# Recommendation tower: embedding lookups, pairwise dot products and a three-layer MLP

A Trainium2 kernel in raw Bass, and a series of changes to it. Each change is traced through the code, then its result is given.

The kernel handles 2048 samples in eight blocks of 256, each block in two halves of 128. GpSimd gathers rows for 17 fields, and the tensor engine transposes them through `ps_t`; nine small tables are looked up by one-hot matmuls into `ps_o`, and the scalar engine places both kinds in `emb`. Gram matmuls give all pairwise products, which go through the DRAM `scratch` to be re-read as `x`; three dense layers follow, the first two with operands split into FP32r high and low parts. The layers of block i − 1 run inside the loop body of block i, while the sync engine loads indices and dense features ahead; the weights are loaded at start-up. Cross-engine order is kept by counting semaphores, most of them awaited at counts that grow with the block number, and two-deep PSUM and one-hot buffers are reused once their counts show that they were read.

## The inputs

The reference program's inputs, by name, type and shape:

~~~text
r_dense_features: float32 [2048, 128]
ids: int32 [2048, 26]
tbl_0: float32 [1250, 128]
tbl_1: float32 [125000, 128]
tbl_2: float32 [12500, 128]
tbl_3: float32 [1000, 128]
tbl_4: float32 [12500, 128]
tbl_5: float32 [12500, 128]
tbl_6: float32 [12500, 128]
tbl_7: float32 [1000, 128]
tbl_8: float32 [1250, 128]
tbl_9: float32 [1000, 128]
tbl_10: float32 [1000, 128]
tbl_11: float32 [1000, 128]
tbl_12: float32 [12500, 128]
tbl_13: float32 [1000, 128]
tbl_14: float32 [1250, 128]
tbl_15: float32 [1000, 128]
tbl_16: float32 [12500, 128]
tbl_17: float32 [1000, 128]
tbl_18: float32 [12500, 128]
tbl_19: float32 [12500, 128]
tbl_20: float32 [1250, 128]
tbl_21: float32 [1000, 128]
tbl_22: float32 [1000, 128]
tbl_23: float32 [12500, 128]
tbl_24: float32 [1000, 128]
tbl_25: float32 [1000, 128]
W_top1: float32 [607, 512]
b_top1: float32 [512]
W_top2: float32 [512, 256]
b_top2: float32 [256]
W_top3: float32 [256, 1]
~~~

## The kernel

This version passes the check below.

~~~python
from contextlib import ExitStack
import concourse.bass as bass
import numpy as np
from concourse import mybir
BATCH, FIELDS, DIM = 2048, 26, 128
FEATURES = FIELDS + 1
SMALL_ROWS = 1000
ONEHOT = [3, 7, 9, 10, 11, 13, 15, 17, 21]
GATHER = [f for f in range(FIELDS) if f not in ONEHOT]
SLOTS = [0] + [1 + f for f in GATHER] + [1 + f for f in ONEHOT]
HALF = 128
BLOCK = 2 * HALF
BLOCKS = BATCH // BLOCK
SHIFTS = FEATURES // 2
PAIR_F = 9
PAIR_CHUNKS = FEATURES // PAIR_F
PAIR_ROWS = PAIR_F * SHIFTS
N1, N2 = 512, 256
def build_tower(nc, dense_t, gather_ids, onehot_ids, tables, small_tables, row_numbers,
                identity, w1_pairs, w1_dense, b1, w2, b2, w3, out):
    f32, f32r, i32 = mybir.dt.float32, mybir.dt.float32r, mybir.dt.int32
    ALU, ACT = mybir.AluOpType, mybir.ActivationFunctionType
    NG, NO = len(GATHER), len(ONEHOT)
    GROUP = 4
    GROUPS = [(s, min(GROUP, NG - s)) for s in range(0, NG, GROUP)]
    NGR = len(GROUPS)
    TCHUNKS = 8
    TPART = SMALL_ROWS // TCHUNKS
    UNITS = [range(k, min(k + 2, NO)) for k in range(0, NO, 2)]
    NU = len(UNITS)
    QUADS, QROWS = 4, 32
    BANK_ROWS = QROWS // 2
    WRAP = FEATURES + SHIFTS
    TB = BLOCK // QUADS
    XCHUNKS = PAIR_CHUNKS + 1
    K1, K2 = N1 // 128, N2 // 128
    scratch = nc.dram_tensor("interaction_scratch", (FEATURES, WRAP, QUADS, TB), f32,
                             kind="Internal").ap()
    ctx = ExitStack()
    with ctx:
        def sb(name, shape, dt=f32):
            return ctx.enter_context(nc.sbuf_tensor(name, shape, dt))
        def sem(name):
            return ctx.enter_context(nc.semaphore(name))
        ident = sb("ident", [128, 128])
        rownum = sb("rownum", [TPART, TCHUNKS])
        idx = [sb(f"idx{h}", [128, NG], i32) for h in range(2)]
        oh_ids = sb("oh_ids", [TPART, NO, BLOCK], i32)
        rows = [sb(f"rows{h}", [128, NG, DIM]) for h in range(2)]
        EW = HALF * FEATURES
        emb = [sb(f"emb{h}", [128, EW + 32 - FEATURES]) for h in range(2)]
        tbl = [sb(f"tbl_{p}", [TPART, NO, TCHUNKS, DIM], f32r) for p in ("hi", "lo")]
        onehot = [sb(f"onehot{s}", [TPART, TCHUNKS, BLOCK], f32r) for s in range(2)]
        dense = sb("dense", [128, BLOCK])
        inter = sb("inter", [128, WRAP, TB])
        x = sb("x", [128, XCHUNKS, BLOCK])
        xr = [sb(f"x_{p}", [128, XCHUNKS, BLOCK], f32r) for p in ("hi", "lo")]
        w1r = [sb(f"w1_{p}", [128, XCHUNKS, N1], f32r) for p in ("hi", "lo")]
        w2r = [sb(f"w2_{p}", [128, K1, N2], f32r) for p in ("hi", "lo")]
        w3s = sb("w3s", [128, K2])
        b1s = sb("b1s", [128, K1])
        b2s = sb("b2s", [128, K2])
        h1 = sb("h1", [128, K1, BLOCK])
        h1r = [sb(f"h1_{p}", [128, K1, BLOCK], f32r) for p in ("hi", "lo")]
        h2 = sb("h2", [128, K2, BLOCK])
        stage = [t[:, :, :].rearrange("p c b -> p (c b)") for t in (x, h1)]
        ycol = sb("ycol", [128, 2 * BLOCKS])
        yrow = sb("yrow", [2 * BLOCKS, 128])
        def pb(name):
            return ctx.enter_context(nc.psum_tensor(name, [128, 512], f32))
        ps_t = [pb(f"ps_t{b}") for b in range(2)]
        ps_o = [pb(f"ps_o{b}") for b in range(2)]
        ps_g = [pb(f"ps_g{b}") for b in range(2)]
        ps_m = [pb(f"ps_m{b}") for b in range(2)]
        last_l1 = [p[:, 0:BLOCK] for p in (ps_m[0], ps_o[0], ps_o[1], ps_t[0])]
        last_l2 = [p[:, 0:BLOCK] for p in ps_g]
        consts_loaded = sem("consts_loaded")
        stage_loaded = [sem(f"stage_loaded{s}") for s in range(2)]
        idx_loaded = [sem(f"idx_loaded{h}") for h in range(2)]
        oh_ids_loaded = sem("oh_ids_loaded")
        dense_loaded = sem("dense_loaded")
        gathered = [[sem(f"gathered{h}_{g}") for g in range(NGR)] for h in range(2)]
        stage_split = sem("stage_split")
        onehot_ready = sem("onehot_ready")
        onehot_used = sem("onehot_used")
        onehot_placed = sem("onehot_placed")
        dense_placed = sem("dense_placed")
        transposed = sem("transposed")
        rows_placed = sem("rows_placed")
        gram_done = sem("gram_done")
        gram_copied = sem("gram_copied")
        inter_stored = sem("inter_stored")
        x_loaded = [sem(f"x_loaded{c}") for c in range(XCHUNKS)]
        stage_hi = sem("stage_hi")
        w1_dense_added = sem("w1_dense_added")
        x_hi = sem("x_hi")
        h1_hi = sem("h1_hi")
        x_split = sem("x_split")
        l1_done = sem("l1_done")
        h1_ready = sem("h1_ready")
        h1_split = sem("h1_split")
        l2_done = sem("l2_done")
        h2_ready = sem("h2_ready")
        l3_done = sem("l3_done")
        y_copied = sem("y_copied")
        y_turned = sem("y_turned")
        y_row = sem("y_row")
        pool_step, sp_step, dve_step = sem("pool_step"), sem("sp_step"), sem("dve_step")
        out_stored = sem("out_stored")
        def wait(eng, s, value):
            if not isinstance(value, int) or value > 0:
                eng.wait_ge(s, value)
        items = [(small_tables[k].rearrange("(p c) d -> p (c d)", c=TCHUNKS), TPART, TCHUNKS * DIM)
                 for k in range(NO)]
        items += [(w1_pairs[:, 0:2, :].rearrange("p c n -> p (c n)"), PAIR_ROWS, 2 * N1),
                  (w1_pairs[:, 2, :], PAIR_ROWS, N1),
                  (w1_dense.rearrange("p c n -> p (c n)"), 128, 2 * N1),
                  (w2.rearrange("p c n -> p (c n)"), 128, K1 * N2)]
        DENSE_ITEM = NO + 2
        def split_of(n):
            if n < NO:
                parts = [t[:, n, :, :].rearrange("p c d -> p (c d)") for t in tbl]
            elif n == NO:
                parts = [t[0:PAIR_ROWS, 0:2, :].rearrange("p c n -> p (c n)") for t in w1r]
            elif n == NO + 1:
                parts = [t[0:PAIR_ROWS, 2, :] for t in w1r]
            elif n == DENSE_ITEM:
                parts = [t[:, PAIR_CHUNKS, :] for t in w1r]
            else:
                parts = [t[:, :, :].rearrange("p c n -> p (c n)") for t in w2r]
            return (N1 if n in (NO + 1, DENSE_ITEM) else 1024, *parts)
        block = ctx.enter_context(nc.Block())
        @block.sync
        def _(sp):
            def load_idx(i, h):
                sp.dma_start(idx[h][:, :], gather_ids[2 * i + h]).then_inc(idx_loaded[h], 16)
            def load_oh_ids(i):
                src = onehot_ids[i]
                sp.dma_start(oh_ids[:, :, :].rearrange("p k b -> p (k b)"),
                             src.to_broadcast([TPART, NO * BLOCK])).then_inc(oh_ids_loaded, 16)
            def load_dense(i):
                sp.dma_start(dense[:, :], dense_t[i]).then_inc(dense_loaded, 16)
            def load_stage(n):
                src, r, w = items[n]
                if n >= 2:
                    sp.wait_ge(stage_split, n - 1)
                sp.dma_start(stage[n % 2][0:r, 0:w], src).then_inc(stage_loaded[n % 2], 16)
            def next_idx(i, h):
                sp.wait_ge(transposed, NGR * (2 * i + h + 1))
                sp.sem_inc(sp_step, 1)
                load_idx(i + 1, h)
            def next_dense(i):
                sp.wait_ge(dense_placed, 2 * (i + 1))
                sp.sem_inc(sp_step, 1)
                load_dense(i + 1)
            def next_oh_ids(i):
                sp.wait_ge(onehot_ready, NO * (i + 1))
                sp.sem_inc(sp_step, 1)
                load_oh_ids(i + 1)
            def next_block_loads(i):
                next_dense(i)
                next_idx(i, 0)
                next_oh_ids(i)
                next_idx(i, 1)
            def turn_interactions(i):
                wait(sp, x_split, XCHUNKS * i)
                sp.sem_inc(sp_step, 1)
                sp.dma_start(x[:, PAIR_CHUNKS, :], dense_t[i]).then_inc(x_loaded[PAIR_CHUNKS], 16)
                sp.wait_ge(gram_copied, 8 * (i + 1))
                sp.sem_inc(sp_step, 1)
                for j in range(QUADS):
                    sp.dma_start(scratch[:, :, j, :], inter[QROWS * j:QROWS * j + FEATURES, :, :]
                                 ).then_inc(inter_stored, 16)
                sp.wait_ge(inter_stored, 16 * QUADS * (i + 1))
                for c in range(PAIR_CHUNKS):
                    src = bass.AP(tensor=scratch.tensor,
                                  offset=(PAIR_F * c * (WRAP + 1) + 1) * BLOCK,
                                  ap=[[(WRAP + 1) * BLOCK, PAIR_F], [BLOCK, SHIFTS], [1, BLOCK]])
                    sp.dma_start(x[0:PAIR_ROWS, c, :], src).then_inc(x_loaded[c], 16)
            load_idx(0, 0)
            load_idx(0, 1)
            sp.dma_start(rownum[:, :], row_numbers).then_inc(consts_loaded, 16)
            load_oh_ids(0)
            load_stage(0)
            load_stage(1)
            load_dense(0)
            for dst, src in ((ident, identity), (w3s, w3), (b1s, b1), (b2s, b2)):
                sp.dma_start(dst[:, :], src).then_inc(consts_loaded, 16)
            for n in range(2, len(items)):
                if n == NO:
                    next_dense(0)
                    next_idx(0, 0)
                if n == NO + 1:
                    next_oh_ids(0)
                load_stage(n)
            next_idx(0, 1)
            sp.wait_ge(stage_split, len(items))
            turn_interactions(0)
            with sp.Fori(1, BLOCKS - 1) as i:
                next_block_loads(i)
                turn_interactions(i)
            turn_interactions(BLOCKS - 1)
            sp.wait_ge(y_row, 1)
            sp.dma_start(out, yrow[:, :]).then_inc(out_stored, 16)
            sp.wait_ge(out_stored, 16)
        @block.gpsimd
        def _(pool):
            def gather_half(i, h):
                pool.wait_ge(idx_loaded[h], 16 * (i + 1))
                for g, (s, n) in enumerate(GROUPS):
                    wait(pool, transposed, 2 * NGR * (i - 1) + NGR * h + g + 1)
                    pool.sem_inc(pool_step, 1)
                    for k in range(s, s + n):
                        pool.indirect_dma_start(
                            rows[h][:, k, :], None, tables[k],
                            bass.IndirectOffsetOnAxis(ap=idx[h][:, k:k + 1], axis=0),
                        ).then_inc(gathered[h][g], 16)
            gather_half(0, 0)
            gather_half(0, 1)
            with pool.Fori(1, BLOCKS) as i:
                gather_half(i, 0)
                gather_half(i, 1)
        @block.tensor
        def _(pe):
            def onehot_lookups(i, fields):
                for k in fields:
                    u = k // 2
                    if isinstance(i, int) and i == 0:
                        pe.wait_ge(stage_split, k + 1)
                    pe.wait_ge(onehot_ready, NO * i + k + 1)
                    if k % 2 == 0:
                        wait(pe, onehot_placed, 2 * (NU * i + (u - 1 if u else 0)))
                    o = ps_o[u % 2][:, BLOCK * (k % 2):BLOCK * (k % 2 + 1)]
                    for c in range(TCHUNKS):
                        for p in range(2):
                            mm = pe.matmul(o, tbl[p][:, k, c, :], onehot[k % 2][:, c, :],
                                           start=(c + p == 0), stop=(c == TCHUNKS - 1 and p == 1))
                    mm.then_inc(onehot_used, 1)
            def transposes(i, h, g):
                s, n = GROUPS[g]
                q = NGR * h + g
                pe.wait_ge(gathered[h][g], 16 * n * (i + 1))
                wait(pe, rows_placed, 2 * NGR * i + q - 1)
                for k in range(n):
                    mm = pe.transpose(ps_t[q % 2][:, 128 * k:128 * (k + 1)], rows[h][:, s + k, :],
                                      ident[:, :])
                mm.then_inc(transposed, 1)
            def grams(i, h, q):
                if q == 0:
                    pe.wait_ge(rows_placed, 2 * NGR * i + NGR * (h + 1))
                    pe.wait_ge(onehot_placed, 2 * NU * (i + 1))
                    pe.wait_ge(dense_placed, 2 * (i + 1))
                wait(pe, gram_copied, 2 * (4 * i + 2 * h + q - 1))
                for u in range(BANK_ROWS):
                    for j in range(QUADS):
                        a = (QROWS * j + BANK_ROWS * q + u) * FEATURES
                        mm = pe.matmul(
                            ps_g[q][QROWS * j:QROWS * (j + 1), FEATURES * u:FEATURES * (u + 1)],
                            emb[h][:, a:a + QROWS], emb[h][:, a:a + FEATURES],
                            start=True, stop=True, tile_position=(0, QROWS * j))
                mm.then_inc(gram_done, 1)
            def split_products(o, w, v, chunks, n, ready=None):
                terms = [(c, a, b) for c in chunks for a, b in ((0, 0), (0, 1), (1, 0))]
                for m, (c, a, b) in enumerate(terms):
                    if ready and (a, b) == (0, 0):
                        pe.wait_ge(*ready(c))
                    r = PAIR_ROWS if w is w1r and c < PAIR_CHUNKS else 128
                    mm = pe.matmul(o, w[a][0:r, c, 128 * n:128 * (n + 1)], v[b][0:r, c, :],
                                   start=(m == 0), stop=(m == len(terms) - 1))
                return mm
            def layer1(m, n):
                if n == 0:
                    wait(pe, h2_ready, K2 * m)
                if n == 2:
                    wait(pe, y_copied, m)
                o = ps_m[n // 2][:, BLOCK * (n % 2):BLOCK * (n % 2 + 1)]
                order = (PAIR_CHUNKS, *range(PAIR_CHUNKS))
                split_products(o, w1r, xr, order, n,
                               (lambda c: (x_split, XCHUNKS * m + order.index(c) + 1)) if n == 0 else None
                               ).then_inc(l1_done, 1)
            def layer2(m, n):
                if n == 0:
                    pe.wait_ge(h1_split, K1 * (m + 1))
                o = ps_m[0][:, BLOCK * n:BLOCK * (n + 1)]
                split_products(o, w2r, h1r, range(K1), n).then_inc(l2_done, 1)
            def layer3(m):
                pe.wait_ge(h2_ready, K2 * (m + 1))
                for t in range(2):
                    for c in range(K2):
                        mm = pe.matmul(ps_m[1][:, t:t + 1], h2[:, c, 128 * t:128 * (t + 1)],
                                       w3s[:, c:c + 1], start=(c == 0), stop=(c == K2 - 1))
                mm.then_inc(l3_done, 1)
            def last_layers(m):
                pe.wait_ge(h2_ready, K2 * m)
                pe.wait_ge(rows_placed, 2 * NGR * (m + 1))
                pe.wait_ge(onehot_placed, 2 * NU * (m + 1))
                for k, c in enumerate((PAIR_CHUNKS, *range(PAIR_CHUNKS))):
                    pe.wait_ge(x_split, XCHUNKS * m + k + 1)
                    r = PAIR_ROWS if c < PAIR_CHUNKS else 128
                    for n in range(K1):
                        for a, b in ((0, 0), (0, 1), (1, 0)):
                            mm = pe.matmul(last_l1[n], w1r[a][0:r, c, 128 * n:128 * (n + 1)],
                                           xr[b][0:r, c, :], start=(k + a + b == 0),
                                           stop=(k == XCHUNKS - 1 and a == 1))
                        if k == XCHUNKS - 1:
                            mm.then_inc(l1_done, 1)
                for c in range(K1):
                    pe.wait_ge(h1_split, K1 * m + c + 1)
                    if c == 0:
                        pe.wait_ge(gram_copied, 8 * (m + 1))
                    for n in range(K2):
                        for a, b in ((0, 0), (0, 1), (1, 0)):
                            mm = pe.matmul(last_l2[n], w2r[a][:, c, 128 * n:128 * (n + 1)],
                                           h1r[b][:, c, :], start=(c + a + b == 0),
                                           stop=(c == K1 - 1 and a == 1))
                        if c == K1 - 1:
                            mm.then_inc(l2_done, 1)
            def body(i, first=False, last=False):
                if first:
                    onehot_lookups(i, UNITS[0])
                for u in range(1, NU):
                    transposes(i, 0, u - 1)
                    onehot_lookups(i, UNITS[u])
                for g in range(NU - 1, NGR):
                    transposes(i, 0, g)
                if first:
                    grams(i, 0, 0)
                    for g in range(NGR):
                        transposes(i, 1, g)
                    grams(i, 0, 1)
                    onehot_lookups(i + 1, UNITS[0][:1])
                    grams(i, 1, 0)
                    onehot_lookups(i + 1, UNITS[0][1:])
                    grams(i, 1, 1)
                    return
                layer1(i - 1, 0)
                grams(i, 0, 0)
                layer1(i - 1, 1)
                transposes(i, 1, 0)
                transposes(i, 1, 1)
                grams(i, 0, 1)
                layer1(i - 1, 2)
                if last:
                    for g in range(2, NGR):
                        transposes(i, 1, g)
                    layer1(i - 1, 3)
                    grams(i, 1, 0)
                    grams(i, 1, 1)
                    layer2(i - 1, 0)
                    layer2(i - 1, 1)
                    layer3(i - 1)
                    return
                transposes(i, 1, 2)
                layer1(i - 1, 3)
                for g in range(3, NGR - 1):
                    transposes(i, 1, g)
                layer2(i - 1, 0)
                transposes(i, 1, NGR - 1)
                onehot_lookups(i + 1, UNITS[0][:1])
                grams(i, 1, 0)
                layer2(i - 1, 1)
                grams(i, 1, 1)
                onehot_lookups(i + 1, UNITS[0][1:])
                layer3(i - 1)
            pe.wait_ge(consts_loaded, 16 * 5)
            body(0, first=True)
            pe.wait_ge(stage_split, len(items))
            with pe.Fori(1, BLOCKS - 1) as i:
                body(i)
            body(BLOCKS - 1, last=True)
            last_layers(BLOCKS - 1)
            pe.wait_ge(y_copied, BLOCKS - 1)
            layer3(BLOCKS - 1)
            pe.wait_ge(y_copied, BLOCKS)
            pe.transpose(ps_t[0][0:2 * BLOCKS, 0:128], ycol[:, :], ident[:, :]).then_inc(y_turned, 1)
        @block.scalar
        def _(act):
            def split_hi(n):
                w, hi, lo = split_of(n)
                if n == DENSE_ITEM:
                    act.wait_ge(w1_dense_added, 1)
                act.wait_ge(stage_loaded[n % 2], 16 * (n // 2 + 1))
                nc.scalar.activation(hi, stage[n % 2][0:items[n][1], 0:w], ACT.Copy
                                     ).then_inc(stage_hi, 1)
            def emb_view(h):
                return emb[h][:, 0:EW].rearrange("d (r f) -> d r f", f=FEATURES)
            def place_onehot(i, u):
                if u == 0:
                    wait(act, gram_done, 4 * i)
                n = len(UNITS[u])
                act.wait_ge(onehot_used, NO * i + 2 * u + n)
                f = 1 + NG + 2 * u
                for h in range(2):
                    src = ps_o[u % 2][:, 0:BLOCK * n].rearrange(
                        "d (k j h t) -> d k j h t", k=n, h=2, t=QROWS)[:, :, :, h, :]
                    dst = emb_view(h)[:, :, f:f + n].rearrange("d (j t) k -> d k j t", t=QROWS)
                    nc.scalar.activation(dst, src, ACT.Copy).then_inc(onehot_placed, 1)
            def place_rows(i, h, g):
                if g == 0:
                    wait(act, gram_done, 4 * (i - 1) + 2 * (h + 1))
                s, n = GROUPS[g]
                q = NGR * h + g
                act.wait_ge(transposed, 2 * NGR * i + q + 1)
                src = ps_t[q % 2][:, 0:128 * n].rearrange("d (k r) -> d r k", r=128)
                nc.scalar.activation(emb_view(h)[:, :, 1 + s:1 + s + n], src, ACT.Copy
                                     ).then_inc(rows_placed, 1)
            def copy_grams(i, h, q):
                if h == 0 and q == 0:
                    wait(act, inter_stored, 16 * QUADS * i)
                act.wait_ge(gram_done, 4 * i + 2 * h + q + 1)
                src = ps_g[q][:, 0:BANK_ROWS * FEATURES].rearrange("p (t g) -> p g t", g=FEATURES)
                t = QROWS * h + BANK_ROWS * q
                nc.scalar.activation(inter[:, 0:FEATURES, t:t + BANK_ROWS], src, ACT.Copy
                                     ).then_inc(gram_copied, 1)
                nc.scalar.activation(inter[:, FEATURES:WRAP, t:t + BANK_ROWS], src[:, 0:SHIFTS, :],
                                     ACT.Copy).then_inc(gram_copied, 1)
            def relu1(m, bank):
                if bank == 0:
                    wait(act, h1_split, K1 * m)
                act.wait_ge(l1_done, K1 * m + 2 * bank + 2)
                for n in (2 * bank, 2 * bank + 1):
                    nc.scalar.activation(h1[:, n, :], ps_m[bank][:, BLOCK * (n % 2):BLOCK * (n % 2 + 1)],
                                         ACT.Relu, bias=b1s[:, n:n + 1]).then_inc(h1_ready, 1)
            def relu2(m):
                wait(act, l3_done, m)
                act.wait_ge(l2_done, K2 * (m + 1))
                for n in range(K2):
                    nc.scalar.activation(h2[:, n, :], ps_m[0][:, BLOCK * n:BLOCK * (n + 1)],
                                         ACT.Relu, bias=b2s[:, n:n + 1]).then_inc(h2_ready, 1)
            def body(i, first=False, last=False):
                if first:
                    for k in (*UNITS[0], *UNITS[1]):
                        split_hi(k)
                place_onehot(i, 0)
                for u in range(1, NU):
                    place_rows(i, 0, u - 1)
                    if first and u + 1 < NU:
                        for k in UNITS[u + 1]:
                            split_hi(k)
                    place_onehot(i, u)
                for g in range(NU - 1, NGR):
                    place_rows(i, 0, g)
                if first:
                    for n in range(NO, len(items)):
                        split_hi(n)
                    copy_grams(i, 0, 0)
                    for g in range(NGR):
                        place_rows(i, 1, g)
                    copy_grams(i, 0, 1)
                    copy_grams(i, 1, 0)
                    copy_grams(i, 1, 1)
                    return
                copy_grams(i, 0, 0)
                relu1(i - 1, 0)
                place_rows(i, 1, 0)
                place_rows(i, 1, 1)
                copy_grams(i, 0, 1)
                for g in range(2, NGR):
                    place_rows(i, 1, g)
                    if g == 2 and not last:
                        relu1(i - 1, 1)
                if last:
                    relu1(i - 1, 1)
                copy_grams(i, 1, 0)
                if not last:
                    relu2(i - 1)
                copy_grams(i, 1, 1)
                if last:
                    relu2(i - 1)
            def last_relus(m):
                act.wait_ge(h1_split, K1 * m)
                for n in range(K1):
                    act.wait_ge(l1_done, K1 * m + n + 1)
                    nc.scalar.activation(h1[:, n, :], last_l1[n], ACT.Relu, bias=b1s[:, n:n + 1]
                                         ).then_inc(h1_ready, 1)
                act.wait_ge(l3_done, m)
                for n in range(K2):
                    act.wait_ge(l2_done, K2 * m + n + 1)
                    nc.scalar.activation(h2[:, n, :], last_l2[n], ACT.Relu, bias=b2s[:, n:n + 1]
                                         ).then_inc(h2_ready, 1)
            act.wait_ge(consts_loaded, 16 * 5)
            body(0, first=True)
            with act.Fori(1, BLOCKS - 1) as i:
                body(i)
            body(BLOCKS - 1, last=True)
            last_relus(BLOCKS - 1)
        @block.vector
        def _(dve):
            def split_lo(n):
                r = items[n][1]
                w, hi, lo = split_of(n)
                s = stage[n % 2]
                if n == DENSE_ITEM:
                    dve.wait_ge(stage_loaded[n % 2], 16 * (n // 2 + 1))
                    nc.vector.tensor_tensor(s[:, 0:N1], s[:, 0:N1], s[:, N1:2 * N1], ALU.add
                                            ).then_inc(w1_dense_added, 1)
                dve.wait_ge(stage_hi, n + 1)
                nc.vector.tensor_tensor(lo, s[0:r, 0:w], hi.bitcast(f32), ALU.subtract
                                        ).then_inc(stage_split, 1)
            def make_onehot(i, k):
                if k == 0:
                    dve.wait_ge(oh_ids_loaded, 16 * (i + 1))
                wait(dve, onehot_used, NO * i + (k - 1 if k else 0))
                for c in range(TCHUNKS):
                    op = nc.vector.tensor_scalar(onehot[k % 2][:, c, :], oh_ids[:, k, :],
                                                 rownum[:, c:c + 1], None, ALU.is_equal)
                op.then_inc(onehot_ready, 1)
            def place_dense(i):
                dve.wait_ge(dense_loaded, 16 * (i + 1))
                wait(dve, gram_done, 4 * i)
                for h in range(2):
                    src = dense[:, :].rearrange("d (j h t) -> d j h t", h=2, t=QROWS)[:, :, h, :]
                    dst = emb[h][:, 0:EW].rearrange("d (j t f) -> d j t f", t=QROWS, f=FEATURES)
                    nc.vector.tensor_copy(dst[:, :, :, 0], src).then_inc(dense_placed, 1)
            def split_x(m, c):
                k = (c + 1) % XCHUNKS
                if k == 0:
                    wait(dve, l1_done, K1 * m)
                r = 128 if c == PAIR_CHUNKS else PAIR_ROWS
                dve.wait_ge(x_loaded[c], 16 * (m + 1))
                nc.vector.tensor_copy(xr[0][0:r, c, :], x[0:r, c, :]).then_inc(x_hi, 1)
                dve.wait_ge(x_hi, XCHUNKS * m + k + 1)
                nc.vector.tensor_tensor(xr[1][0:r, c, :], x[0:r, c, :],
                                        xr[0][0:r, c, :].bitcast(f32), ALU.subtract
                                        ).then_inc(x_split, 1)
            def split_h1(m):
                wait(dve, l2_done, K2 * m)
                for n in range(K1):
                    dve.wait_ge(h1_ready, K1 * m + n + 1)
                    nc.vector.tensor_copy(h1r[0][:, n, :], h1[:, n, :]).then_inc(h1_hi, 1)
                    dve.wait_ge(h1_hi, K1 * m + n + 1)
                    nc.vector.tensor_tensor(h1r[1][:, n, :], h1[:, n, :],
                                            h1r[0][:, n, :].bitcast(f32), ALU.subtract
                                            ).then_inc(h1_split, 1)
            def copy_y(m):
                dve.wait_ge(l3_done, m + 1)
                dve.sem_inc(dve_step, 1)
                nc.vector.tensor_copy(ycol[:, bass.ds(2 * m, 2)], ps_m[1][:, 0:2]
                                      ).then_inc(y_copied, 1)
            dve.wait_ge(consts_loaded, 16 * 5)
            for h in range(2):
                nc.vector.memset(emb[h][:, EW:], 0.0)
            place_dense(0)
            for k in range(NO):
                split_lo(k)
                make_onehot(0, k)
            for k in range(2):
                make_onehot(1, k)
            for n in range(NO, len(items)):
                split_lo(n)
            def body(i, last=False):
                for k in range(2, 5):
                    make_onehot(i, k)
                place_dense(i)
                for k in range(5, NO):
                    make_onehot(i, k)
                for c in (PAIR_CHUNKS, *range(PAIR_CHUNKS)):
                    split_x(i - 1, c)
                if not last:
                    make_onehot(i + 1, 0)
                split_h1(i - 1)
                if not last:
                    make_onehot(i + 1, 1)
                    copy_y(i - 1)
            with dve.Fori(1, BLOCKS - 1) as i:
                body(i)
            body(BLOCKS - 1, last=True)
            for c in (PAIR_CHUNKS, *range(PAIR_CHUNKS)):
                split_x(BLOCKS - 1, c)
            copy_y(BLOCKS - 2)
            split_h1(BLOCKS - 1)
            copy_y(BLOCKS - 1)
            dve.wait_ge(y_turned, 1)
            nc.vector.tensor_copy(yrow[:, :], ps_t[0][0:2 * BLOCKS, 0:128]).then_inc(y_row, 1)
def kernel(**inputs):
    import concourse.bacc as bacc
    from concourse.bass_utils import run_bass_kernel_spmd
    a = {k: np.asarray(v) for k, v in inputs.items()}
    ids = a["ids"].reshape(BLOCKS, 4, 2, 32, FIELDS)
    gather_ids = ids[..., GATHER].transpose(0, 2, 1, 3, 4).reshape(2 * BLOCKS, HALF, len(GATHER))
    onehot_ids = a["ids"].reshape(BLOCKS, BLOCK, FIELDS)[..., ONEHOT].transpose(0, 2, 1)
    dense_t = a["r_dense_features"].reshape(BLOCKS, BLOCK, DIM).transpose(0, 2, 1)
    w1 = a["W_top1"]
    row_of, n = {}, DIM
    for f in range(FEATURES):
        for g in range(f + 1, FEATURES):
            row_of[f, g] = n
            n += 1
    order = [row_of[tuple(sorted((SLOTS[f], SLOTS[(f + k) % FEATURES])))]
             for f in range(FEATURES) for k in range(1, SHIFTS + 1)]
    w1_pairs = w1[order].reshape(PAIR_CHUNKS, PAIR_ROWS, N1).transpose(1, 0, 2)
    w1_dense = np.stack([w1[:DIM], w1[n:]], axis=1)
    named = {
        "dense_t": dense_t,
        "gather_ids": gather_ids,
        "onehot_ids": onehot_ids.reshape(BLOCKS, 1, len(ONEHOT) * BLOCK),
        "tables": [a[f"tbl_{f}"] for f in GATHER],
        "small_tables": [a[f"tbl_{f}"] for f in ONEHOT],
        "row_numbers": np.arange(SMALL_ROWS, dtype=np.float32).reshape(SMALL_ROWS // 8, 8),
        "identity": np.eye(128, dtype=np.float32),
        "w1_pairs": w1_pairs,
        "w1_dense": w1_dense,
        "b1": a["b_top1"].reshape(N1 // 128, 128).T,
        "w2": a["W_top2"].reshape(N1 // 128, 128, N2).transpose(1, 0, 2),
        "b2": a["b_top2"].reshape(N2 // 128, 128).T,
        "w3": a["W_top3"].reshape(N2 // 128, 128).T,
    }
    nc = bacc.Bacc("TRN2", target_bir_lowering=False, num_devices=1)
    arrays = {}
    def declare(name, array):
        array = np.ascontiguousarray(array)
        arrays[name] = array
        return nc.dram_tensor(name, array.shape, mybir.dt.from_np(array.dtype), kind="ExternalInput").ap()
    args = {}
    for name, v in named.items():
        args[name] = ([declare(f"{name}_{n}", t) for n, t in enumerate(v)] if isinstance(v, list)
                      else declare(name, v))
    args["out"] = nc.dram_tensor("out", (2 * BLOCKS, HALF), mybir.dt.float32, kind="ExternalOutput").ap()
    build_tower(nc, **args)
    result = run_bass_kernel_spmd(nc, [arrays], core_ids=[0])
    return result.results[0]["out"].reshape(BATCH, 1)
~~~

## The check

Each version is built for the chip and then run in the instruction-level simulator with its race detector on. The run must end, and the outputs must be finite and agree with the reference within bounds. A version can fail by a data race (a PSUM bank conflict among them), a semaphore race, a deadlock, NaN or inf, wrong values, a read of memory that it has not written, or a refusal by the build. The simulator fills memory that was never written with NaN and refuses most reads of bytes that still belong to an earlier tile.

## Change 1, to the kernel above

~~~diff
--- before.py
+++ after.py
@@ -544,30 +544,30 @@
             for k in range(NO):
                 split_lo(k)
                 make_onehot(0, k)
+            place_dense(0)
+            for n in range(NO, len(items)):
+                split_lo(n)
             for k in range(2):
                 make_onehot(1, k)
-            for n in range(NO, len(items)):
-                split_lo(n)
             def body(i, last=False):
                 for k in range(2, 5):
                     make_onehot(i, k)
                 place_dense(i)
+                split_x(i - 1, PAIR_CHUNKS)
                 for k in range(5, NO):
                     make_onehot(i, k)
-                for c in (PAIR_CHUNKS, *range(PAIR_CHUNKS)):
+                for c in range(PAIR_CHUNKS):
                     split_x(i - 1, c)
-                if not last:
-                    make_onehot(i + 1, 0)
                 split_h1(i - 1)
                 if not last:
-                    make_onehot(i + 1, 1)
-                    copy_y(i - 1)
+                    for k in range(2):
+                        make_onehot(i + 1, k)
+                copy_y(i - 1)
             with dve.Fori(1, BLOCKS - 1) as i:
                 body(i)
             body(BLOCKS - 1, last=True)
             for c in (PAIR_CHUNKS, *range(PAIR_CHUNKS)):
                 split_x(BLOCKS - 1, c)
-            copy_y(BLOCKS - 2)
             split_h1(BLOCKS - 1)
             copy_y(BLOCKS - 1)
             dve.wait_ge(y_turned, 1)
~~~

The change adds a `place_dense(0)` call after block 0's one-hots and reorders `split_lo`, `make_onehot`, `split_x` and `copy_y` on the vector engine. Two things are to be checked: whether `copy_y(i - 1)` in the last body waits only on work that can finish by then, and whether `dense_placed` counts match the blocks that `grams` and `next_dense` take them to mean.

In the last body `copy_y(6)` waits for `l3_done` at 7, raised by `layer3(6)`. Ahead of that on the tensor engine stand layer 1 and layer 2 of block 6 and the grams of block 7. They need the `split_x` and `split_h1` calls of block 6 and the one-hots and dense column of block 7, all earlier on the vector engine. No `split_x` of block 7 is needed, so the wait ends.

`place_dense(0)` still stands before the loop over `split_lo(k)`, so the added call is a second one. The first raises `dense_placed` to 2. At `n == NO` the sync engine has waited for `stage_split` at 7 only; `next_dense(0)` finds its 2 and issues `load_dense(1)` into `dense`. The second call follows `make_onehot(0, 8)` and waits for `dense_loaded` at 16, which `load_dense(0)` met. Its `tensor_copy` reads `dense` while block 1's DMA writes it: a data race.

The second call also lifts `dense_placed` to 4, which `grams` and `next_dense(1)` take as block 1 placed. Every later block's count is 2 too high as well, but all of that comes after this read.

Verdict: it fails with a data race.

Result: the version failed with a data race.

~~~text
RaceCondition: Single-core race (core 0)
READ(dense) without proper synchronization with prior op WRITE(dense) that updates dense_loaded to 32, but this READ only waited on dense_loaded >= 16. The prior op is SDMA packets on HWDGE queue of SP (qSPDynamicHW) engines 0,1,2,3,4,5,6,7,8,9,10,11,12,13,14,15 (#18 on engine 0).
Prior Instruction I-79 :  SP DMACopy out=[dt.float32@dense_set:[[256, 128], [1, 256]]] in=[dt.float32@dense_t_set+32768:[[256, 128], [1, 256]]] queue=qSPDynamicHW mode=Copy oob_is_err=True cce_op=AluOpType.bypass single_packet=False ant_dge_precooked=True  update:S[dense_loaded]+=16
Current Instruction I-2676 : DVE TensorCopy wait:S[dense_loaded]>=16 out=[dt.float32@emb0_set:[[3461, 128], [27, 128]]] in=[dt.float32@dense_set:[[256, 128], [64, 4], [1, 32]]]  update:S[dense_placed]++1
~~~

## Change 2, to the kernel above

~~~diff
--- before.py
+++ after.py
@@ -350,17 +350,16 @@
                     layer2(i - 1, 1)
                     layer3(i - 1)
                     return
+                layer1(i - 1, 3)
+                transposes(i, 1, 1)
                 transposes(i, 1, 2)
-                layer1(i - 1, 3)
-                for g in range(3, NGR - 1):
+                grams(i, 0, 1)
+                for g in range(3, NGR):
                     transposes(i, 1, g)
                 layer2(i - 1, 0)
-                transposes(i, 1, NGR - 1)
-                onehot_lookups(i + 1, UNITS[0][:1])
                 grams(i, 1, 0)
                 layer2(i - 1, 1)
                 grams(i, 1, 1)
-                onehot_lookups(i + 1, UNITS[0][1:])
                 layer3(i - 1)
             pe.wait_ge(consts_loaded, 16 * 5)
             body(0, first=True)
@@ -369,7 +368,6 @@
                 body(i)
             body(BLOCKS - 1, last=True)
             last_layers(BLOCKS - 1)
-            pe.wait_ge(y_copied, BLOCKS - 1)
             layer3(BLOCKS - 1)
             pe.wait_ge(y_copied, BLOCKS)
             pe.transpose(ps_t[0][0:2 * BLOCKS, 0:128], ycol[:, :], ident[:, :]).then_inc(y_turned, 1)
~~~

The change rewrites the tail of the tensor engine's loop body, adding `transposes(i, 1, 1)` and `grams(i, 0, 1)` calls, removing the `onehot_lookups(i + 1, ...)` calls, and dropping a `y_copied` wait before the final `layer3`. Two things are to be checked: whether each block raises `transposed` and `gram_done` by the counts their waiters assume, and whether every block's `UNITS[0]` lookups are issued.

The loop body already runs `transposes(i, 1, 1)` and `grams(i, 0, 1)` above the rewritten lines. With the added calls a block raises `transposed` 11 times and `gram_done` 5 times, where the waiters assume 10 and 4. `transposes(i, 1, 1)` has q = 6, writes `ps_t[0]` and waits for `rows_placed` at 10·i + 5. In block 1 its first call raises `transposed` to 17, which releases `place_rows(1, 1, 1)` to read `ps_t[0]`; that read raises `rows_placed` to 17 when it ends.

The second call again waits for only 15. Between the two calls, `grams(1, 0, 1)`, `layer1(0, 2)` and `layer1(0, 3)` await no half-1 placement. The tensor write and the scalar read thus meet in one bank on the same partitions, which the Trainium skill's "PSUM — Partial Sum Buffer" calls a collision that the hardware does not arbitrate.

`UNITS[0]` of block 1 is looked up in `body(0, first=True)`; blocks 2 to 7 relied on the removed calls. `onehot_used` would stop at 18 while `make_onehot(2, 2)` waits for 19, a deadlock in block 2, after block 1's race.

Verdict: it fails with a data race.

Result: the version failed with a data race.

~~~text
PsumBankConflict: PSUM bank conflict (core 0): PE WRITE(ps_t0) and the earlier Activation READ(ps_t0) both use PSUM bank 0, partitions 0-31, and nothing orders them: the earlier instruction is Activation instruction #62 and engine PE is only synchronized with Activation instructions through #56. Two engines may not access one 2048-byte PSUM bank within the same 32-partition quadrant at the same time, reads included and whether or not their bytes overlap (here partitions 0-127 on Activation and 0-127 on PE): the bank is one single-ported RAM per partition and the hardware does not arbitrate. On trn2 the NEFF runs to completion and NRT reports TRAINIUM_NC_ERROR_TYPE_PSUM_COLLISION (NRT_EXEC_COMPLETED_WITH_ERR, code 1004), a colliding read can return corrupted data and a colliding Activation or DVE write is mostly dropped; measured for every pairing of a PE write, an Activation read or write and a DVE read or write in one block, clean across quadrants and across banks. Order the two with a semaphore wait, or put them on different banks. (neuron-cc's scheduler fences such pairs, in a pass concourse does not run; Tile serializes the accesses to each PSUM bank.)
[cut]
~~~

## Change 3, to the kernel above

~~~diff
--- before.py
+++ after.py
@@ -74,7 +74,9 @@
         ps_m = [pb(f"ps_m{b}") for b in range(2)]
         last_l1 = [p[:, 0:BLOCK] for p in (ps_m[0], ps_o[0], ps_o[1], ps_t[0])]
         last_l2 = [p[:, 0:BLOCK] for p in ps_g]
-        consts_loaded = sem("consts_loaded")
+        rownum_loaded = sem("rownum_loaded")
+        ident_loaded = sem("ident_loaded")
+        w3_biases_loaded = sem("w3_biases_loaded")
         stage_loaded = [sem(f"stage_loaded{s}") for s in range(2)]
         idx_loaded = [sem(f"idx_loaded{h}") for h in range(2)]
         oh_ids_loaded = sem("oh_ids_loaded")
@@ -178,14 +180,15 @@
                                   ap=[[(WRAP + 1) * BLOCK, PAIR_F], [BLOCK, SHIFTS], [1, BLOCK]])
                     sp.dma_start(x[0:PAIR_ROWS, c, :], src).then_inc(x_loaded[c], 16)
             load_idx(0, 0)
+            load_stage(0)
+            sp.dma_start(rownum[:, :], row_numbers).then_inc(rownum_loaded, 16)
+            load_oh_ids(0)
+            load_stage(1)
+            sp.dma_start(ident[:, :], identity).then_inc(ident_loaded, 16)
+            load_dense(0)
             load_idx(0, 1)
-            sp.dma_start(rownum[:, :], row_numbers).then_inc(consts_loaded, 16)
-            load_oh_ids(0)
-            load_stage(0)
-            load_stage(1)
-            load_dense(0)
-            for dst, src in ((ident, identity), (w3s, w3), (b1s, b1), (b2s, b2)):
-                sp.dma_start(dst[:, :], src).then_inc(consts_loaded, 16)
+            for dst, src in ((w3s, w3), (b1s, b1), (b2s, b2)):
+                sp.dma_start(dst[:, :], src).then_inc(w3_biases_loaded, 16)
             for n in range(2, len(items)):
                 if n == NO:
                     next_dense(0)
@@ -352,19 +355,19 @@
                     return
                 transposes(i, 1, 2)
                 layer1(i - 1, 3)
-                for g in range(3, NGR - 1):
+                for g in range(3, NGR):
                     transposes(i, 1, g)
-                layer2(i - 1, 0)
-                transposes(i, 1, NGR - 1)
                 onehot_lookups(i + 1, UNITS[0][:1])
                 grams(i, 1, 0)
+                layer2(i - 1, 0)
                 layer2(i - 1, 1)
                 grams(i, 1, 1)
                 onehot_lookups(i + 1, UNITS[0][1:])
                 layer3(i - 1)
-            pe.wait_ge(consts_loaded, 16 * 5)
+            pe.wait_ge(ident_loaded, 16)
             body(0, first=True)
             pe.wait_ge(stage_split, len(items))
+            pe.wait_ge(w3_biases_loaded, 16 * 3)
             with pe.Fori(1, BLOCKS - 1) as i:
                 body(i)
             body(BLOCKS - 1, last=True)
@@ -377,8 +380,6 @@
         def _(act):
             def split_hi(n):
                 w, hi, lo = split_of(n)
-                if n == DENSE_ITEM:
-                    act.wait_ge(w1_dense_added, 1)
                 act.wait_ge(stage_loaded[n % 2], 16 * (n // 2 + 1))
                 nc.scalar.activation(hi, stage[n % 2][0:items[n][1], 0:w], ACT.Copy
                                      ).then_inc(stage_hi, 1)
@@ -441,8 +442,6 @@
                 for g in range(NU - 1, NGR):
                     place_rows(i, 0, g)
                 if first:
-                    for n in range(NO, len(items)):
-                        split_hi(n)
                     copy_grams(i, 0, 0)
                     for g in range(NGR):
                         place_rows(i, 1, g)
@@ -478,8 +477,8 @@
                     act.wait_ge(l2_done, K2 * m + n + 1)
                     nc.scalar.activation(h2[:, n, :], last_l2[n], ACT.Relu, bias=b2s[:, n:n + 1]
                                          ).then_inc(h2_ready, 1)
-            act.wait_ge(consts_loaded, 16 * 5)
             body(0, first=True)
+            act.wait_ge(w3_biases_loaded, 16 * 3)
             with act.Fori(1, BLOCKS - 1) as i:
                 body(i)
             body(BLOCKS - 1, last=True)
@@ -494,6 +493,10 @@
                     dve.wait_ge(stage_loaded[n % 2], 16 * (n // 2 + 1))
                     nc.vector.tensor_tensor(s[:, 0:N1], s[:, 0:N1], s[:, N1:2 * N1], ALU.add
                                             ).then_inc(w1_dense_added, 1)
+                    dve.wait_ge(w1_dense_added, 1)
+                if n >= NO:
+                    dve.wait_ge(stage_loaded[n % 2], 16 * (n // 2 + 1))
+                    nc.vector.tensor_copy(hi, s[0:r, 0:w]).then_inc(stage_hi, 1)
                 dve.wait_ge(stage_hi, n + 1)
                 nc.vector.tensor_tensor(lo, s[0:r, 0:w], hi.bitcast(f32), ALU.subtract
                                         ).then_inc(stage_split, 1)
@@ -537,19 +540,22 @@
                 dve.sem_inc(dve_step, 1)
                 nc.vector.tensor_copy(ycol[:, bass.ds(2 * m, 2)], ps_m[1][:, 0:2]
                                       ).then_inc(y_copied, 1)
-            dve.wait_ge(consts_loaded, 16 * 5)
             for h in range(2):
                 nc.vector.memset(emb[h][:, EW:], 0.0)
-            place_dense(0)
             for k in range(NO):
                 split_lo(k)
+                if k == 0:
+                    dve.wait_ge(rownum_loaded, 16)
                 make_onehot(0, k)
-            for k in range(2):
+                if k == 1:
+                    place_dense(0)
+            split_lo(NO)
+            for k in range(3):
                 make_onehot(1, k)
-            for n in range(NO, len(items)):
+            for n in range(NO + 1, len(items)):
                 split_lo(n)
             def body(i, last=False):
-                for k in range(2, 5):
+                for k in range(3, 5):
                     make_onehot(i, k)
                 place_dense(i)
                 for k in range(5, NO):
@@ -561,6 +567,7 @@
                 split_h1(i - 1)
                 if not last:
                     make_onehot(i + 1, 1)
+                    make_onehot(i + 1, 2)
                     copy_y(i - 1)
             with dve.Fori(1, BLOCKS - 1) as i:
                 body(i)
~~~

The change splits `consts_loaded` into three semaphores, moves the later `hi` splits to the vector engine, reorders startup loads and `layer2`, and builds a third one-hot ahead. Two things are to be checked: whether `make_onehot(i + 1, 2)` can always get its `onehot_used` count without a wait cycle, and whether `stage_hi` counts items in order with two engines raising it.

`make_onehot(i + 1, 2)` refills `onehot[0]` and waits for `onehot_used` at 9·(i + 1) + 1, the field-0 lookup of block i + 1. That lookup needs `make_onehot(i + 1, 0)`, earlier on the vector engine, and block i's `onehot_placed`. The tensor work ahead of it, layer 1 of block i − 1, the transposes and the half-0 grams, needs `split_x(i - 1, c)`, `place_dense(i)` and the previous body's `copy_y`, all earlier too. `copy_y(i - 1)` follows and needs `layer3(i - 1)`, behind the field-1 lookup, whose one-hot is built. At start-up, `body(0, first=True)` reaches field 0 of block 1 without any item past 9, because the scalar engine no longer runs `split_hi(n)` before `copy_grams(0, 0, 0)`.

The scalar engine raises `stage_hi` for items 0 to 8. `split_lo(8)` waits for 9, so the count is 9 when `split_lo(9)` begins, and from there only the vector engine adds: copy, increment, wait for n + 1, giving 10 to 13. Each count names its item. For `DENSE_ITEM`, `dve.wait_ge(w1_dense_added, 1)` orders the sum before the copy.

Verdict: it passes the check.

Result: the version passed the check.
